# A change to a kernel

A Trainium2 kernel in raw Bass. Each change is traced through the code before it is run; then its result is given, and at the end why.

## The inputs

From the reference program:

~~~python
kernel_name = 'mk_conv_preact_d2_conv_nhwc384_r4_37ca4e'
~~~

The reference program's inputs, by name, type and shape:

~~~text
x: float32 [32, 56, 56, 96]
L0_conv_qkv_w: float32 [288, 96]
L0_conv_qkv_b: float32 [288]
L0_conv_proj_w: float32 [96, 96]
L0_conv_proj_b: float32 [96]
L0_conv_rel_table: float32 [169, 12]
~~~

## The kernel

This version passes the check below. Parts that the changes do not touch are left out, as marked.

~~~python
from contextlib import ExitStack
import numpy as np
import concourse.bass as bass
from concourse import mybir
F32 = mybir.dt.float32
BF16 = mybir.dt.bfloat16
ALU = mybir.AluOpType
ACT = mybir.ActivationFunctionType
AX = mybir.AxisListType
IMAGES, SIDE, C = 32, 56, 96
WIN, SHIFT, HEADS = 7, 3, 12
L = WIN * WIN
D = C // HEADS
UNITS = SIDE // WIN
PAIRS = SIDE // WIN // 2
STEPS = UNITS * PAIRS
TOK = UNITS * L
HQ = 4
HG = HEADS // HQ
HP = HEADS // 2
HALF = HEADS // 2 * L
SC = HEADS * L
VC = 2 * (D + 1)
GRP = 3
EPS = 1e-5
TINY = 1e-36
ROWS2 = 2 * SIDE
TILES = 4
GROUPS = SIDE // (2 * TILES)
GTOK = TILES * ROWS2
ALL_UNITS = IMAGES * UNITS
ALL_STEPS = IMAGES * STEPS
ALL_GROUPS = IMAGES * GROUPS
LOADS = UNITS
LOAD_AT, FILL_AT, STATS_AT, HIGH_AT, LOW_AT = -74, -46, -45, -24, -22
QK_AT, V_AT, O_AT, TURN_O_AT, PROJ_AT, X1_AT, X1_STATS_AT = -11, 0, 6, 7, 8, 9, 11
STAGE_AT = -6
Y_AT, WIDE_AT, DEEP_AT, RATIO_AT, OUT_AT, STORE_AT = 45, 46, 47, 48, 49, 50
NORM1 = dict(aggr=-17, mean=-16, dev=-15, var=-15, root=-14, scale=-13, bias=-13, fold=-12, fold_v=-2)
NORM2 = dict(aggr=38, mean=39, dev=40, var=40, root=41, scale=42, bias=42, fold=43)
FIRST_SLOT, END_SLOT = LOAD_AT, STEPS * (IMAGES - 1) + 4 * GROUPS + STORE_AT
K_ID, K_ROLL, K_BAND, K_GRP = 0, 128, 240, 336
K_MASK = 432
K_HALF = K_MASK + 4 * L
K_WIDE = K_HALF + 2
K_COUNT = K_WIDE + ROWS2
K_N = K_COUNT + ROWS2
def shape_constants():
    k = np.zeros((128, K_N), np.float32)
    k[:, K_ID:K_ID + 128] = np.eye(128)
    for j in range(2 * SIDE):
        k[j // SIDE * SIDE + (j % SIDE + SHIFT) % SIDE, K_ROLL + j] = 1
    for c in range(C):
        k[max(0, c - 10):min(C, c + 10), K_BAND + c] = 1
        k[c // GRP * GRP:(c // GRP + 1) * GRP, K_GRP + c] = 1.0 / GRP
    place = (np.arange(SIDE) + SHIFT) % SIDE
    near = (np.abs(place[:, None] - place[None, :]) <= 2).astype(np.float32)
    for h in range(2):
        rows = slice(SIDE * h, SIDE * h + SIDE)
        k[rows, K_WIDE + SIDE * h:K_WIDE + SIDE * h + SIDE] = near
        k[rows, K_COUNT + SIDE * h:K_COUNT + SIDE * h + SIDE] = near * near.sum(0)[None, :]
    t = np.arange(L)
    region = [t // WIN >= WIN - SHIFT, t % WIN >= WIN - SHIFT]
    for last_row in range(2):
        for last_col in range(2):
            for w in range(2):
                cut = np.zeros((L, L), bool)
                if last_row:
                    cut |= region[0][:, None] != region[0][None, :]
                if last_col and w == 1:
                    cut |= region[1][:, None] != region[1][None, :]
                at = K_MASK + (2 * last_row + last_col) * L
                k[64 * w:64 * w + L, at:at + L] = np.where(cut, -100.0, 0.0)
    for h in range(2):
        k[64 * h:64 * h + L, K_HALF + h] = 1
    return k
def units(s, at):
    k = s - at
    return [k // 4] if k % 4 == 0 and 0 <= k // 4 < ALL_UNITS else []
def images(s, at):
    k = s - at
    return [k // STEPS] if k % STEPS == 0 and 0 <= k // STEPS < IMAGES else []
def group_of(k):
    m, v = divmod(k - Y_AT // 4, UNITS)
    return GROUPS * m + v if 0 <= m < IMAGES and v < GROUPS else None
def groups(s, at):
    k = s - at
    if k % 4:
        return []
    g = group_of(k // 4 + Y_AT // 4)
    return [] if g is None else [g]
def steps(j):
    return [j] if 0 <= j < ALL_STEPS else []
def build(nc, x, wT, bias_row, pT, pb_row, flipped, consts, out):
    ctx = ExitStack()
    with ctx:
        def sb(name, shape, dt=F32):
            return ctx.enter_context(nc.sbuf_tensor(name, shape, dt))
        def psum(name, shape):
            return ctx.enter_context(nc.psum_tensor(name, shape, F32))
        def signal(name):
            return ctx.enter_context(nc.semaphore(name))
        K = sb("K", [128, K_N])
        ident = K[:, K_ID:K_ID + 128]
# ... lines 105 to 110 left out
        WT = sb("WT", [C + 1, 3 * C])
        W32 = sb("W32", [C + 1, 3 * C])
        WH = sb("WH", [C + 1, 3 * C], BF16)
        WL = sb("WL", [C + 1, 3 * C], BF16)
        PT = sb("PT", [C + 1, C])
        DG = sb("DG", [C + 1, C])
        table = [sb(f"table{i}", [128, SC]) for i in range(4)]
        tok_in = [sb(f"tok_in{i}", [2 * SIDE, 4, C]) for i in range(LOADS)]
        X = [sb(f"X{i}", [C, UNITS * TOK]) for i in range(2)]
        XH = sb("XH", [C + 1, UNITS * TOK + 16], BF16)
        XL = sb("XL", [C + 1, UNITS * TOK + 16], BF16)
        qn = [[sb(f"qn{p}{i}", [C, 2 * TOK], BF16) for i in range(2)] for p in "hl"]
        kn = [[sb(f"kn{p}{i}", [C, 2 * TOK], BF16) for i in range(2)] for p in "hl"]
        QS = [sb(f"QS{i}", [128, HG, 2 * TOK + 16], BF16) for i in range(2)]
        KS = sb("KS", [128, HG, 2 * TOK], BF16)
        KE = [sb(f"KE{i}", [128, HEADS, 2 * TOK], BF16) for i in range(2)]
        V = [sb(f"V{i}", [128, UNITS, HP, 2, D + 1]) for i in range(2)]
        T = [sb(f"T{i}", [128, HEADS, 64]) for i in range(4)]
        MX = [sb(f"MX{i}", [128, HEADS]) for i in range(4)]
        P32 = [sb(f"P32{i}", [128, HEADS, L]) for i in range(3)]
        bias_raw = P32[0][:, :, :].rearrange("p h k -> p (h k)").rearrange("p (k h) -> p k h", h=HEADS)
        rden = sb("rden", [128, PAIRS * HEADS])
        O = [sb(f"O{i}", [128, PAIRS, C]) for i in range(2)]
        OT = sb("OT", [C + 1, TOK])
        X1 = [sb(f"X1{i}", [C + 1, SIDE, SIDE]) for i in range(2)]
        Y = sb("Y", [ROWS2, TILES, C])
        SQ = sb("SQ", [ROWS2, TILES, C])
        wsq = sb("wsq", [C, GTOK])
        wy2 = sb("wy2", [C, GTOK])
        rd = sb("rd", [ROWS2, TILES * C])
        dent = sb("dent", [ROWS2, TILES * C])
        numt = sb("numt", [ROWS2, TILES * C])
        tok_out = [sb(f"tok_out{i}", [ROWS2, TILES, C]) for i in range(2)]
        stats = [sb(f"stats{i}", [C, UNITS, 6]) for i in range(2)]
        mv = [sb(f"mv{i}", [C, 2]) for i in range(2)]
        g = [sb(f"g{i}", [C, 14]) for i in range(2)]
# ... lines 147 to 151 left out
        bankA, bankB, bankC = (psum(f"pM{i}", [128, 512]) for i in range(3))
# ... lines 153 to 161 left out
        stored = [signal(f"stored{i}") for i in range(2)]
        xT_made = signal("xT_made")
        x_kept = signal("x_kept")
# ... lines 165 to 170 left out
        ql_made = signal("ql_made")
        kh_made = signal("kh_made")
        kl_made = signal("kl_made")
# ... lines 174 to 180 left out
        p_made = signal("p_made")
        pv_made = signal("pv_made")
        rden_made = signal("rden_made")
        o_made = signal("o_made")
        oT_made = signal("oT_made")
        o_kept = signal("o_kept")
        proj_made = signal("proj_made")
        x1_made = signal("x1_made")
        x1_stats = signal("x1_stats")
        norm_pe = [signal("norm1_pe"), signal("norm2_pe")]
        norm_dve = [signal("norm1_dve"), signal("norm2_dve")]
        norm_act = [signal("norm1_act"), signal("norm2_act")]
        PE_LINKS, ACT_LINKS, DVE_LINKS = 3, 2, (16, 12)
        y_made = signal("y_made")
        sq_kept = signal("sq_kept")
        y_kept = signal("y_kept")
        wsq_made = signal("wsq_made")
        wsq_kept = signal("wsq_kept")
        wy_made = signal("wy_made")
# ... lines 200 to 209 left out
        def win_order(ap):
            return ap.rearrange("c (w i j) -> c i w j", w=UNITS, i=WIN)
        def image_rows(first, h2, tiles):
            rows = [(first + h2 + 2 * t + SHIFT) % SIDE for t in range(tiles)]
            cut = [t for t in range(1, tiles) if rows[t] < rows[t - 1]]
            edges = [0] + cut + [tiles]
            return [(a, b - a, rows[a]) for a, b in zip(edges[:-1], edges[1:])]
        def unit_runs(u):
            return [(h2, run) for h2 in range(2) for run in image_rows(WIN * u, h2, 4 - h2)]
        def store_runs(v):
            return [(h2, run) for h2 in range(2) for run in image_rows(2 * TILES * v, h2, TILES)]
        def loads_before(U):
            return 16 * sum(len(unit_runs(u % UNITS)) for u in range(U % LOADS, U + 1, LOADS))
        def stores_before(G):
            return 16 + 32 * sum(len(store_runs(k % GROUPS)) for k in range(G % 2, G, 2))
        scores_operands = [KS, QS[0], QS[1], KE[0], KE[1]]
        block = ctx.enter_context(nc.Block())
        @block.sync
        def _(sp):
            def load(U):
                m, u = divmod(U, UNITS)
                if U >= LOADS:
                    sp.wait_ge(xT_made, U - LOADS + 1)
                for h2, (t, n, row) in unit_runs(u):
                    src = x[m][row:row + 2 * n - 1:2, :, :].rearrange("t w c -> w t c")
                    sp.dma_start(tok_in[U % LOADS][SIDE * h2:SIDE * h2 + SIDE, t:t + n, :], src
                                 ).then_inc(loaded[U % LOADS], 16)
            def stage(S):
                b = S % 2
                sp.wait_ge(kl_made, 2 * S + 2)
                if S:
                    sp.wait_ge(staged, 16 * (3 * HG + HQ) * S)
                for r, part in enumerate((0, 0, 1)):
                    for gq in range(HG):
                        sp.dma_start(KS[r:128:4, gq, :], kn[part][b][32 * gq:32 * gq + 32, :]
                                     ).then_inc(k_stacked, 16)
                sp.wait_ge(ql_made, 2 * S + 2)
                if S >= 2:
                    sp.wait_ge(scores_made, 2 * PAIRS * (S - 1))
                for r, part in enumerate((0, 1, 0)):
                    for gq in range(HG):
                        sp.dma_start(QS[b][r:128:4, gq, 0:2 * TOK], qn[part][b][32 * gq:32 * gq + 32, :]
                                     ).then_inc(staged, 16)
                sp.wait_ge(k_stacked, 16 * 3 * HG * (S + 1))
                for i in range(HQ):
                    rows = slice(32 * i, 32 * i + 32)
                    sp.dma_start(KE[b][rows, i::HQ, :], KS[rows, :, :]).then_inc(staged, 16)
            def store(G):
                m, v = divmod(G, GROUPS)
                sp.wait_ge(out_made, G + 1)
                for h2, (t, n, row) in store_runs(v):
                    dst = out[m][row:row + 2 * n - 1:2, :, :].rearrange("t w c -> w t c")
                    at, cut = SIDE * h2, SIDE - SHIFT
                    sp.dma_start(dst[SHIFT:, :, :], tok_out[G % 2][at:at + cut, t:t + n, :]
                                 ).then_inc(stored[G % 2], 16)
                    sp.dma_start(dst[0:SHIFT, :, :], tok_out[G % 2][at + cut:at + SIDE, t:t + n, :]
                                 ).then_inc(stored[G % 2], 16)
            sp.dma_start(K[:, :], consts).then_inc(consts_in, 16)
            for U in range(UNITS):
                load(U)
            sp.dma_start(WT[0:C, :], wT).then_inc(consts_in, 16)
            sp.dma_start(WT[C:C + 1, :], bias_row).then_inc(consts_in, 16)
            sp.dma_start(PT[0:C, :], pT).then_inc(consts_in, 16)
            sp.dma_start(PT[C:C + 1, :], pb_row).then_inc(consts_in, 16)
            for i in range(2):
                sp.dma_start(tok_out[i][0:1, 0, :], pb_row).then_inc(stored[i], 16)
            sp.wait_ge(pool_fills, 1)
            for q in range(L):
                i, j = q // WIN, q % WIN
                src = flipped[WIN - 1 - i:2 * WIN - 1 - i, WIN - 1 - j:2 * WIN - 1 - j, :]
                sp.dma_start(bias_raw[q:q + 65:64, :, :].rearrange("p (i j) h -> p i (j h)", i=WIN),
                             src.rearrange("(o i) j h -> o i (j h)", o=1).broadcast_to([2, WIN, WIN * HEADS])
                             ).then_inc(bias_in, 16)
            sp.wait_ge(dve_fills, len(scores_operands))
            for s in range(FIRST_SLOT, END_SLOT + 1):
                for U in units(s, LOAD_AT):
                    if U >= UNITS:
                        load(U)
                for U in units(s, STAGE_AT - 4):
                    if U % 2:
                        stage(U // 2)
                for G in groups(s, STORE_AT):
                    store(G)
            for i in range(2):
                sp.wait_ge(stored[i], stores_before(ALL_GROUPS + (ALL_GROUPS - i) % 2))
        @block.tensor
        def _(pe):
            def turn_x(U):
                pe.wait_ge(loaded[U % LOADS], loads_before(U))
                k = (4 * U + FILL_AT - 2) // 4
                G = group_of(k)
                if G is not None:
                    pe.wait_ge(y_kept, G + 1)
                elif k >= 0:
                    pe.wait_ge(v_kept, 2 * (k + 1))
                elif U:
                    pe.wait_ge(x_kept, U)
                for t in range(4):
                    n = 2 * SIDE if t < 3 else SIDE
                    mm = pe.transpose(bankA[0:C, 2 * SIDE * t:2 * SIDE * t + n], tok_in[U % LOADS][0:n, t, :],
                                      roll[0:n, 0:n])
                mm.then_inc(xT_made, 1)
            def project(dst, col, u, done):
                xs = slice(TOK * u, TOK * u + TOK)
                pe.matmul(dst[0:C, 0:TOK], WH[:, col:col + C], XH[:, xs], start=True, stop=False)
                pe.matmul(dst[0:C, 0:TOK], WH[:, col:col + C], XL[:, xs], start=False, stop=False)
                pe.matmul(dst[0:C, 0:TOK], WL[:, col:col + C], XH[:, xs], start=False, stop=True
                          ).then_inc(done, 1)
            def qk(U):
                m, u = divmod(U, UNITS)
                if u == 0:
                    pe.wait_ge(norm_dve[0], DVE_LINKS[0] * m + 14)
                pe.wait_ge(xl_made, U + 1)
                if U >= 5:
                    pe.wait_ge(x1_made, U - 4)
                elif U:
                    pe.wait_ge(ql_made, U)
                project(bankB, 0, u, q_made)
                G = group_of(U - 4)
                if G is not None:
                    pe.wait_ge(out_made, G + 1)
                elif U:
                    pe.wait_ge(kl_made, U)
                project(bankC, C, u, k_made)
            def values(U):
                m, u = divmod(U, UNITS)
                if u == 0:
                    pe.wait_ge(norm_dve[0], DVE_LINKS[0] * m + 16)
                pe.wait_ge(xl_made, min(U + 2, ALL_UNITS) if u < UNITS - 1 else U + 1)
                if U >= 2:
                    pe.wait_ge(o_kept, U - 1)
                else:
                    pe.wait_ge(x_kept, U + 12)
                for w in range(2):
                    for p in range(PAIRS):
                        at = TOK * u + L * (2 * p + w)
                        xh, xl = XH[:, at:at + 64], XL[:, at:at + 64]
                        col = (2 * p + w) * C // 2
                        for part, (lhs, rhs) in enumerate(((xh, WH), (xh, WL), (xl, WH))):
                            for h in range(2):
                                wv = rhs[:, 2 * C:3 * C].rearrange("c (a h d) -> c a h d", h=2, d=D)
                                mm = pe.matmul(bankA[64 * h:64 * h + 64, col:col + C // 2], lhs, wv[:, :, h, :],
                                               start=(part == 0), stop=(part == 2))
                mm.then_inc(v_made, 1)
            def scores(j):
                U, p = divmod(j, PAIRS)
                u = U % UNITS
                if j % (2 * PAIRS) == 0:
# ... lines 358 to 360 left out
                Q, E = QS[u // 2 % 2], KE[u // 2 % 2]
                for w in range(2):
                    at = TOK * (u % 2) + L * (2 * p + w)
                    for gq, h0, h1 in ((0, 0, 4), (1, 4, 6), (1, 6, 8), (2, 8, 12)):
                        bank, col = divmod(h0 * L, HALF)
                        mm = pe.matmul(pS[64 * w:64 * w + 64, bank, col:col + (h1 - h0) * L],
                                       Q[:, gq, at:at + 64], E[:, h0:h1, at:at + L], start=True, stop=True)
                mm.then_inc(scores_made, 1)
            def turn_scores(j):
                pe.wait_ge(shifted, j + 1)
                if j:
                    pe.wait_ge(p_made, j)
                for h in range(HP):
                    c, at = divmod(h, HP // 2)
                    mm = pe.transpose(pP[:, c, 128 * at:128 * at + 128], T[j % 4][:, 2 * h:2 * h + 2, :], ident)
                mm.then_inc(turned, 1)
            def times_v(j):
                U, p = divmod(j, PAIRS)
                pe.wait_ge(p_made, j + 1)
                if p == 0:
                    pe.wait_ge(v_kept, 2 * U + 2)
                    if U:
                        pe.wait_ge(o_made, U)
                for h in range(HP):
                    col = VC * (HP * p + h)
                    for w in range(2):
                        mm = pe.matmul(pO[64 * w:64 * w + L, col:col + VC], P32[j % 3][:, 2 * h + w, :],
                                       V[U % 2][:, 2 * p + w, h, :, :], start=True, stop=True)
                mm.then_inc(pv_made, 1)
            def turn_o(U):
                pe.wait_ge(o_made, U + 1)
                if U + 13 < ALL_UNITS:
                    pe.wait_ge(x_kept, U + 14)
                elif group_of(U + 1) is not None:
                    pe.wait_ge(y_kept, group_of(U + 1) + 1)
                elif U + 1 < ALL_UNITS:
                    pe.wait_ge(v_kept, 2 * (U + 2))
                for p in range(PAIRS):
                    mm = pe.transpose(bankA[0:C, 128 * p:128 * p + 128], O[U % 2][:, p, :], ident)
                mm.then_inc(oT_made, 1)
            def project_o(U):
                pe.wait_ge(o_kept, U + 1)
                G = group_of(U + 1)
                if G is not None:
                    pe.wait_ge(dent_made, G + 1)
                elif U + 4 < ALL_UNITS:
                    pe.wait_ge(ql_made, U + 5)
                pe.matmul(bankB[0:C, 0:TOK], PT[:, :], OT[:, :], start=True, stop=True).then_inc(proj_made, 1)
            def norm_mean(m, which):
                pe.wait_ge(norm_dve[which], DVE_LINKS[which] * m + 1)
                wait_for_statistics_bank(m, which, "mean")
                pe.matmul(bankA[0:C, 0:1], group, mv[which][:, 0:1], start=True, stop=True
                          ).then_inc(norm_pe[which], 1)
            def norm_variance(m, which):
                pe.wait_ge(norm_dve[which], DVE_LINKS[which] * m + 4)
                wait_for_statistics_bank(m, which, "var")
                pe.matmul(bankA[0:C, 0:1], group, g[which][:, V2:V2 + 1], start=True, stop=True
                          ).then_inc(norm_pe[which], 1)
            def norm_bias(m, which):
                pe.wait_ge(norm_dve[which], DVE_LINKS[which] * m + 10)
                wait_for_statistics_bank(m, which, "bias")
                if which:
                    pe.matmul(bankA[C:C + 1, 0:C], g[1][:, NB:NB + 1], ident[0:C, 0:C], start=True, stop=True
                              ).then_inc(norm_pe[1], 1)
                else:
                    pe.matmul(bankA[C:C + 1, 0:3 * C], g[0][:, NB:NB + 1], WT[0:C, :], start=True, stop=True
                              ).then_inc(norm_pe[0], 1)
            def wait_for_statistics_bank(m, which, link):
                s = STEPS * m + (NORM1, NORM2)[which][link]
                for U in units(s, V_AT):
                    pe.wait_ge(v_kept, 2 * U + 2)
                for G in groups(s, Y_AT):
                    pe.wait_ge(y_kept, G + 1)
                for U in units(s, FILL_AT):
                    pe.wait_ge(x_kept, U + 1)
                for U in units(s, TURN_O_AT):
                    pe.wait_ge(o_kept, U + 1)
            def wait_for_statistics(s):
                for which, at, reads in ((0, NORM1, (2, 5, 12)), (1, NORM2, (2, 5, 11))):
                    for link, read in zip(("mean", "var", "bias"), reads):
                        for m in images(s - 1, at[link]):
                            pe.wait_ge(norm_dve[which], DVE_LINKS[which] * m + read)
            def normalise(G):
                m, v = divmod(G, GROUPS)
                if v == 0:
                    pe.wait_ge(norm_dve[1], DVE_LINKS[1] * m + 12)
                k = (STEPS * m + 4 * v + Y_AT) // 4
                if k < ALL_UNITS:
                    pe.wait_ge(v_kept, 2 * (k + 1))
                elif k - 2 < ALL_UNITS:
                    pe.wait_ge(o_kept, k - 1)
                else:
                    pe.wait_ge(y_kept, G)
                for t in range(TILES):
                    row = 2 * (TILES * v + t)
                    mm = pe.matmul(bankA[0:ROWS2, C * t:C * t + C], X1[m % 2][:, row:row + 2, :], DG[:, :],
                                   start=True, stop=True)
                mm.then_inc(y_made, 1)
            def wide_squares(G):
                k = STEPS * (G // GROUPS) // 4 + G % GROUPS + Y_AT // 4
                pe.wait_ge(sq_kept, G + 1)
                if k + 3 < ALL_UNITS:
                    pe.wait_ge(ql_made, k + 4)
                elif k - 2 < ALL_UNITS:
                    pe.wait_ge(x1_made, k - 1)
                else:
                    pe.wait_ge(dent_made, G)
                for t in range(TILES):
                    mm = pe.matmul(bankB[0:C, ROWS2 * t:ROWS2 * t + ROWS2], SQ[:, t, :], wide_count,
                                   start=True, stop=True)
                mm.then_inc(wsq_made, 1)
            def wide_y(G):
                k = STEPS * (G // GROUPS) // 4 + G % GROUPS + Y_AT // 4
                pe.wait_ge(y_kept, G + 1)
                if k + 3 < ALL_UNITS:
                    pe.wait_ge(kl_made, k + 4)
                else:
                    pe.wait_ge(out_made, G)
                for t in range(TILES):
                    mm = pe.matmul(bankC[0:C, ROWS2 * t:ROWS2 * t + ROWS2], Y[:, t, :], wide,
                                   start=True, stop=True)
                mm.then_inc(wy_made, 1)
            def deep_squares(G):
                pe.wait_ge(wsq_kept, G + 1)
                for t in range(TILES):
                    mm = pe.matmul(bankB[0:ROWS2, C * t:C * t + C], wsq[:, ROWS2 * t:ROWS2 * t + ROWS2], band,
                                   start=True, stop=True)
                mm.then_inc(den_made, 1)
            def deep_y(G):
                pe.wait_ge(wy2_kept, G + 1)
                for t in range(TILES):
                    mm = pe.matmul(bankC[0:ROWS2, C * t:C * t + C], wy2[:, ROWS2 * t:ROWS2 * t + ROWS2], band,
                                   start=True, stop=True)
                mm.then_inc(num_made, 1)
            def turn_x1(G):
                m, v = divmod(G, GROUPS)
                pe.wait_ge(numt_made, G + 1)
                for t in range(TILES):
                    row = 2 * (TILES * v + t)
                    mm = pe.matmul(bankC[0:ROWS2, C * t:C * t + C], X1[m % 2][0:C, row:row + 2, :],
                                   ident[0:C, 0:C], start=True, stop=True)
                mm.then_inc(x1T_made, 1)
            pe.wait_ge(consts_in, 16 * 5)
            pe.wait_ge(dve_fills, len(scores_operands) + 1)
            for s in range(FIRST_SLOT, END_SLOT + 1):
                for j in steps(s + 1):
                    scores(j)
                for j in steps(s - 3):
                    times_v(j)
                wait_for_statistics(s)
                for U in units(s, V_AT):
                    values(U)
                for G in groups(s, Y_AT):
                    normalise(G)
                for U in units(s, FILL_AT):
                    turn_x(U)
                for U in units(s, TURN_O_AT):
# ... lines 518 to 540 left out
        def _(act):
            act.preload_act_table_set("natural_log_exp_and_others")
            def keep_x(U):
                m, u = divmod(U, UNITS)
                act.wait_ge(xT_made, U + 1)
                if U >= 2 * UNITS:
                    act.wait_ge(x1_made, U - 2 * UNITS + 1)
                src = bankA[0:C, 0:TOK].rearrange("c (i w j) -> c i w j", i=WIN, w=UNITS)
                act.activation(win_order(X[m % 2][:, TOK * u:TOK * u + TOK]), src, ACT.Copy).then_inc(x_kept, 1)
            def high_qk(U):
                b, s = U // 2 % 2, slice(TOK * (U % 2), TOK * (U % 2) + TOK)
                act.wait_ge(q_made, U + 1)
                if U >= 4:
                    act.wait_ge(staged, 16 * (3 * HG + HQ) * (U // 2 - 1))
                act.activation(qn[0][b][:, s], bankB[0:C, 0:TOK], ACT.Copy).then_inc(qh_made, 1)
                act.wait_ge(k_made, U + 1)
                act.activation(kn[0][b][:, s], bankC[0:C, 0:TOK], ACT.Copy).then_inc(kh_made, 1)
            def keep_v(U):
                act.wait_ge(v_made, U + 1)
                if U >= 2:
                    act.wait_ge(pv_made, PAIRS * (U - 1))
                for h in range(2):
                    ps = slice(64 * h, 64 * h + L)
                    act.activation(V[U % 2][ps, :, :, h, 0:D],
                                   bankA[ps, 0:PAIRS * C].rearrange("p (w a d) -> p w a d", w=UNITS, d=D), ACT.Copy
                                   ).then_inc(v_kept, 1)
            def exponentials(j):
                act.wait_ge(turned, j + 1)
                if j >= 3:
                    act.wait_ge(pv_made, j - 2)
                src = pP[:, :, 0:6 * 64].rearrange("p c (a q) -> p c a q", q=64)[:, :, :, 0:L]
                act.activation(P32[j % 3][:, :, :].rearrange("p (c a) q -> p c a q", c=2), src, ACT.Exp
                               ).then_inc(p_made, 1)
            def keep_o(U):
                act.wait_ge(oT_made, U + 1)
                if U:
                    act.wait_ge(proj_made, U)
                src = bankA[0:C, :].rearrange("c (a q) -> c a q", q=64)[:, :, 0:L]
                act.activation(OT[0:C, :].rearrange("c (a q) -> c a q", q=L), src, ACT.Copy
                               ).then_inc(o_kept, 1)
            def norm_root(m, which):
                gw = g[which]
                act.wait_ge(norm_dve[which], DVE_LINKS[which] * m + 5)
                act.activation(gw[:, LN:LN + 1], gw[:, VE:VE + 1], ACT.Ln).then_inc(norm_act[which], 1)
                act.wait_ge(norm_act[which], ACT_LINKS * m + 1)
                act.activation(gw[:, R0:R0 + 1], gw[:, LN:LN + 1], ACT.Exp, scale=-0.5).then_inc(norm_act[which], 1)
            def keep_y(G):
                src = bankA[0:ROWS2, 0:TILES * C].rearrange("p (t c) -> p t c", c=C)
                act.wait_ge(y_made, G + 1)
                if G:
                    act.wait_ge(wsq_made, G)
                act.activation(SQ[:, :, :], src, ACT.Square).then_inc(sq_kept, 1)
                if G:
                    act.wait_ge(wy_made, G)
                act.activation(Y[:, :, :], src, ACT.Copy).then_inc(y_kept, 1)
            def keep_wide(G):
                act.wait_ge(wsq_made, G + 1)
                if G:
                    act.wait_ge(den_made, G)
                act.activation(wsq[:, :], bankB[0:C, 0:GTOK], ACT.Copy).then_inc(wsq_kept, 1)
                act.wait_ge(wy_made, G + 1)
                if G:
                    act.wait_ge(num_made, G)
                act.activation(wy2[:, :], bankC[0:C, 0:GTOK], ACT.Square).then_inc(wy2_kept, 1)
            def invert(G):
                act.wait_ge(den_made, G + 1)
                if G:
                    act.wait_ge(numt_made, G)
                act.activation(rd[:, :], bankB[0:ROWS2, 0:TILES * C], ACT.Ln, bias=tiny[0:ROWS2, 0:1]
                               ).then_inc(ln_made, 1)
                act.wait_ge(ln_made, G + 1)
                act.activation(rd[:, :], rd[:, :], ACT.Exp, scale=-1.0).then_inc(rd_made, 1)
            act.wait_ge(ones_ended, 1)
            act.wait_ge(dve_setup, 1)
# ... lines 615 to 636 left out
        def _(dve):
            def add_bias(j):
                U, p = divmod(j, PAIRS)
                dve.wait_ge(scores_made, j + 1)
                if j >= 4:
                    dve.wait_ge(turned, j - 3)
                tab = table[2 * (U % UNITS == UNITS - 1) + (p == PAIRS - 1)]
                dve.tensor_tensor(T[j % 4][:, :, 0:L].rearrange("p (b h) k -> p b h k", b=2),
                                  pS[:, :, 0:HALF].rearrange("p b (h k) -> p b h k", k=L),
                                  tab[:, :].rearrange("p (b h k) -> p b h k", b=2, k=L), ALU.add
                                  ).then_inc(biased, 1)
            def maximum(j):
                dve.wait_ge(biased, j + 1)
                dve.tensor_reduce(MX[j % 4][:, :], T[j % 4][:, :, 0:L],
                                  AX.X, ALU.max).then_inc(maxed, 1)
            def low_q(U):
                b, s = U // 2 % 2, slice(TOK * (U % 2), TOK * (U % 2) + TOK)
                dve.wait_ge(qh_made, U + 1)
                dve.tensor_tensor(qn[1][b][:, s], bankB[0:C, 0:TOK], qn[0][b][:, s], ALU.subtract
                                  ).then_inc(ql_made, 1)
            def low_k(U):
                b, s = U // 2 % 2, slice(TOK * (U % 2), TOK * (U % 2) + TOK)
                dve.wait_ge(kh_made, U + 1)
                dve.tensor_tensor(kn[1][b][:, s], bankC[0:C, 0:TOK], kn[0][b][:, s], ALU.subtract
                                  ).then_inc(kl_made, 1)
            got = pO[:, 0:PAIRS * HP * VC].rearrange("p (a d) -> p a d", d=D + 1)
            def invert_sums(U):
                dve.wait_ge(pv_made, PAIRS * U + PAIRS)
                if U:
                    dve.wait_ge(o_made, U)
                dve.reciprocal(rden[:, :], got[:, :, D]).then_inc(rden_made, 1)
            def divide_o(U):
                dve.wait_ge(rden_made, U + 1)
                if U >= 2:
                    dve.wait_ge(oT_made, U - 1)
                dve.tensor_tensor(O[U % 2][:, :, :].rearrange("p a (h d) -> p (a h) d", d=D), got[:, :, 0:D],
                                  rden[:, :].unsqueeze(2).broadcast_to([128, PAIRS * HEADS, D]), ALU.mult
                                  ).then_inc(o_made, 1)
            def add_residual(U):
                m, u = divmod(U, UNITS)
                dve.wait_ge(proj_made, U + 1)
                if m >= 2:
                    dve.wait_ge(x1T_made, GROUPS * (m - 2) + min(u, GROUPS - 1) + 1)
                dst = X1[m % 2][0:C, WIN * u:WIN * u + WIN, :].rearrange("c i (w j) -> c i w j", j=WIN)
                src = bankB[0:C, 0:TOK].rearrange("c (w i j) -> c i w j", w=UNITS, i=WIN)
                dve.tensor_tensor(dst, src, win_order(X[m % 2][:, TOK * u:TOK * u + TOK]), ALU.add
                                  ).then_inc(x1_made, 1)
            def stats_of_x1(U):
                m, u = divmod(U, UNITS)
                dve.wait_ge(x1_made, U + 1)
                dve.bn_stats(stats[1][:, u, :],
                             X1[m % 2][0:C, WIN * u:WIN * u + WIN, :].rearrange("c i w -> c (i w)")
                             ).then_inc(x1_stats, 1)
            def stats_of_x(U):
                m, u = divmod(U, UNITS)
                dve.wait_ge(x_kept, U + 1)
                dve.bn_stats(stats[0][:, u, :], X[m % 2][:, TOK * u:TOK * u + TOK]).then_inc(x_stats, 1)
            def norm_link(m, which, k, ins):
                ins.then_inc(norm_dve[which], 1)
                dve.wait_ge(norm_dve[which], DVE_LINKS[which] * m + k)
            def norm_mean(m, which):
                dve.wait_ge((x_stats, x1_stats)[which], UNITS * (m + 1))
                norm_link(m, which, 1, dve.bn_aggr(mv[which][:, :], stats[which][:, :, :].rearrange("c u s -> c (u s)")))
            def norm_deviation(m, which):
                gw, mw = g[which], mv[which]
                dve.wait_ge(norm_pe[which], PE_LINKS * m + 1)
                norm_link(m, which, 2, dve.tensor_copy(gw[:, MEAN:MEAN + 1], bankA[0:C, 0:1]))
                norm_link(m, which, 3, dve.tensor_tensor(gw[:, DEV:DEV + 1], mw[:, 0:1], gw[:, MEAN:MEAN + 1],
                                                         ALU.subtract))
                norm_link(m, which, 4, dve.scalar_tensor_tensor(
                    out=gw[:, V2:V2 + 1], in0=gw[:, DEV:DEV + 1], scalar=gw[:, DEV:DEV + 1], in1=mw[:, 1:2],
                    op0=ALU.mult, op1=ALU.add))
            def norm_variance(m, which):
                dve.wait_ge(norm_pe[which], PE_LINKS * m + 2)
                norm_link(m, which, 5, dve.tensor_scalar(g[which][:, VE:VE + 1], bankA[0:C, 0:1], EPS,
                                                         None, ALU.add))
            def norm_scale(m, which):
                gw = g[which]
                def col(i):
                    return gw[:, i:i + 1]
# ... lines 717 to 725 left out
            def fold_qk(m):
                qk = slice(0, 2 * C)
                dve.wait_ge(norm_pe[0], PE_LINKS * m + 3)
                norm_link(m, 0, 12, dve.tensor_tensor(W32[C:C + 1, :], bankA[C:C + 1, 0:3 * C], WT[C:C + 1, :],
                                                      ALU.add))
                if m:
                    dve.wait_ge(k_made, UNITS * m)
                norm_link(m, 0, 13, dve.tensor_copy(WH[:, qk], W32[:, qk]))
                norm_link(m, 0, 14, dve.tensor_tensor(WL[:, qk], W32[:, qk], WH[:, qk], ALU.subtract))
            def fold_v(m):
                of_v = slice(2 * C, 3 * C)
                if m:
                    dve.wait_ge(v_made, UNITS * m)
                norm_link(m, 0, 15, dve.tensor_copy(WH[:, of_v], W32[:, of_v]))
                norm_link(m, 0, 16, dve.tensor_tensor(WL[:, of_v], W32[:, of_v], WH[:, of_v], ALU.subtract))
            def fold_norm2(m):
                dve.wait_ge(norm_pe[1], PE_LINKS * m + 3)
                if m:
                    dve.wait_ge(y_made, GROUPS * m)
                norm_link(m, 1, 11, dve.tensor_copy(DG[C:C + 1, :], bankA[C:C + 1, 0:C]))
                norm_link(m, 1, 12, dve.tensor_scalar(DG[0:C, :], ident[0:C, 0:C], g[1][:, RS:RS + 1], None, ALU.mult))
            def scale_squares(G):
                dve.wait_ge(rd_made, G + 1)
                if G:
                    dve.wait_ge(ratio_made, G)
                dve.scalar_tensor_tensor(out=dent[:, :], in0=bankB[0:ROWS2, 0:TILES * C], scalar=TINY,
                                         in1=rd[:, :], op0=ALU.add, op1=ALU.mult).then_inc(dent_made, 1)
            def scale_boxes(G):
                dve.wait_ge(num_made, G + 1)
                if G:
                    dve.wait_ge(out_made, G)
                dve.scalar_tensor_tensor(out=numt[:, :], in0=bankC[0:ROWS2, 0:TILES * C], scalar=TINY,
                                         in1=rd[:, :], op0=ALU.add, op1=ALU.mult).then_inc(numt_made, 1)
            def ratio(G):
                dve.wait_ge(dent_made, G + 1)
                dve.wait_ge(numt_made, G + 1)
                dve.scalar_tensor_tensor(out=numt[:, :], in0=dent[:, :], scalar=-2.0, in1=numt[:, :],
                                         op0=ALU.add, op1=ALU.mult).then_inc(ratio_made, 1)
            def result(G):
                dve.wait_ge(x1T_made, G + 1)
                dve.wait_ge(ratio_made, G + 1)
                dve.wait_ge(stored[G % 2], stores_before(G))
                dve.tensor_tensor(tok_out[G % 2][:, :, :].rearrange("p t c -> p (t c)"),
                                  bankC[0:ROWS2, 0:TILES * C], numt[:, :], ALU.subtract).then_inc(out_made, 1)
            def setup_link(k, ins):
                ins.then_inc(dve_setup, 1)
                dve.wait_ge(dve_setup, k)
            def make_tables():
                dve.wait_ge(bias_in, 16 * L)
                setup_link(5, dve.tensor_copy(table[0][:, :].rearrange("p (h k) -> p h k", h=HEADS),
                                              bias_raw[:, :, :].rearrange("p k h -> p h k")))
                for i, t in enumerate((3, 2, 1, 0)):
                    mask = K[:, K_MASK + L * t:K_MASK + L * t + L].unsqueeze(1).broadcast_to([128, HEADS, L])
                    setup_link(6 + i, dve.tensor_tensor(
                        table[t][:, :].rearrange("p (h k) -> p h k", h=HEADS),
                        table[0][:, :].rearrange("p (h k) -> p h k", h=HEADS), mask, ALU.add))
            for t in scores_operands:
                dve.memset(t[tuple([slice(None)] * len(t.shape))], 0.0).then_inc(dve_fills, 1)
            dve.memset(pO[:, :], 1.0).then_inc(dve_fills, 1)
            dve.wait_ge(consts_in, 16 * 5)
# ... lines 786 to 846 left out
        def _(pool):
            def high_x(U):
                m, u = divmod(U, UNITS)
                s = slice(TOK * u, TOK * u + TOK)
                pool.wait_ge(x_kept, U + 1)
                if m:
                    pool.wait_ge(v_made, U - UNITS + 1)
                pool.tensor_copy(XH[0:C, s], X[m % 2][:, s]).then_inc(xh_made, 1)
            def low_x(U):
                m, u = divmod(U, UNITS)
                s = slice(TOK * u, TOK * u + TOK)
                pool.wait_ge(xh_made, U + 1)
                pool.tensor_tensor(XL[0:C, s], X[m % 2][:, s], XH[0:C, s], ALU.subtract).then_inc(xl_made, 1)
            def shift(j):
                pool.wait_ge(maxed, j + 1)
                t = T[j % 4][:, :, 0:L]
                pool.tensor_tensor(t, t, MX[j % 4][:, :].unsqueeze(2).broadcast_to([128, HEADS, L]),
                                   ALU.subtract).then_inc(shifted, 1)
            zero = [P32[0], XL, V[0], V[1], T[0], T[1], T[2], T[3], O[0], O[1]]
            one = [XH, OT, X1[0], X1[1]]
            for t in zero:
                pool.memset(t[tuple([slice(None)] * len(t.shape))], 0.0).then_inc(pool_fills, 1)
            for t in one:
                pool.memset(t[tuple([slice(None)] * len(t.shape))], 1.0).then_inc(pool_fills, 1)
            pool.wait_ge(pool_fills, len(zero) + len(one))
            pool.memset(XH[0:C, UNITS * TOK:], 0.0).then_inc(ones_ended, 1)
            for s in range(FIRST_SLOT, END_SLOT + 1):
                for j in steps(s + 1):
                    shift(j)
                for U in units(s, HIGH_AT):
                    high_x(U)
                for U in units(s, LOW_AT):
                    low_x(U)
def kernel(x, L0_conv_qkv_w, L0_conv_qkv_b, L0_conv_proj_w, L0_conv_proj_b, L0_conv_rel_table):
    import concourse.bacc as bacc
    from concourse.bass_utils import run_bass_kernel_spmd
    side = 2 * WIN - 1
    arrays = {
        "x": np.ascontiguousarray(x),
        "wT": np.ascontiguousarray(np.asarray(L0_conv_qkv_w).T),
        "bias_row": np.ascontiguousarray(np.asarray(L0_conv_qkv_b).reshape(1, 3 * C)),
        "pT": np.ascontiguousarray(np.asarray(L0_conv_proj_w).T),
        "pb_row": np.ascontiguousarray(np.asarray(L0_conv_proj_b).reshape(1, C)),
        "flipped": np.ascontiguousarray(np.asarray(L0_conv_rel_table).reshape(side, side, HEADS)[::-1, ::-1]),
        "consts": shape_constants(),
    }
    nc = bacc.Bacc("TRN2", target_bir_lowering=False, num_devices=1)
    args = [nc.dram_tensor(k, a.shape, mybir.dt.from_np(a.dtype), kind="ExternalInput").ap()
            for k, a in arrays.items()]
    out = nc.dram_tensor("out", (IMAGES, SIDE, SIDE, C), F32, kind="ExternalOutput").ap()
    build(nc, *args, out)
    r = run_bass_kernel_spmd(nc, [arrays], core_ids=[0])
    return r.results[0]["out"]
~~~

## The check

Each version is built for the chip and then run in the instruction-level simulator with its race detector on. The run must end, and the outputs must be finite and agree with the reference within bounds. A version can fail by a data race, a semaphore race, a deadlock, NaN or inf, wrong values, a read of memory that it has not written, or a refusal by the build. The simulator fills memory that was never written with NaN and refuses most reads of bytes that still belong to an earlier tile.

## Change 1, to the kernel above

~~~diff
--- before.py
+++ after.py
@@ -26,17 +26,19 @@
 TINY = 1e-36
 ROWS2 = 2 * SIDE
 TILES = 4
+PW = SIDE + 4
 GROUPS = SIDE // (2 * TILES)
 GTOK = TILES * ROWS2
 ALL_UNITS = IMAGES * UNITS
 ALL_STEPS = IMAGES * STEPS
 ALL_GROUPS = IMAGES * GROUPS
 LOADS = UNITS
-LOAD_AT, FILL_AT, STATS_AT, HIGH_AT, LOW_AT = -74, -46, -45, -24, -22
-QK_AT, V_AT, O_AT, TURN_O_AT, PROJ_AT, X1_AT, X1_STATS_AT = -11, 0, 6, 7, 8, 9, 11
-STAGE_AT = -6
+LOAD_AT, FILL_AT, STATS_AT, HIGH_AT, LOW_AT = -78, -50, -49, -28, -26
+QK_AT, V_AT, O_AT, TURN_O_AT, PROJ_AT, X1_AT, X1_STATS_AT = -15, 0, 6, 7, 8, 9, 11
+STAGE_AT = -10
+QK_AHEAD, X_AHEAD = (1 - QK_AT) // 4, (2 - FILL_AT) // 4
 Y_AT, WIDE_AT, DEEP_AT, RATIO_AT, OUT_AT, STORE_AT = 45, 46, 47, 48, 49, 50
-NORM1 = dict(aggr=-17, mean=-16, dev=-15, var=-15, root=-14, scale=-13, bias=-13, fold=-12, fold_v=-2)
+NORM1 = dict(aggr=-21, mean=-20, dev=-19, var=-19, root=-18, scale=-17, bias=-17, fold=-16, fold_v=-2)
 NORM2 = dict(aggr=38, mean=39, dev=40, var=40, root=41, scale=42, bias=42, fold=43)
 FIRST_SLOT, END_SLOT = LOAD_AT, STEPS * (IMAGES - 1) + 4 * GROUPS + STORE_AT
 K_ID, K_ROLL, K_BAND, K_GRP = 0, 128, 240, 336
@@ -53,7 +55,7 @@
     for c in range(C):
         k[max(0, c - 10):min(C, c + 10), K_BAND + c] = 1
         k[c // GRP * GRP:(c // GRP + 1) * GRP, K_GRP + c] = 1.0 / GRP
-    place = (np.arange(SIDE) + SHIFT) % SIDE
+    place = np.arange(SIDE)
     near = (np.abs(place[:, None] - place[None, :]) <= 2).astype(np.float32)
     for h in range(2):
         rows = slice(SIDE * h, SIDE * h + SIDE)
@@ -132,7 +134,7 @@
         rden = sb("rden", [128, PAIRS * HEADS])
         O = [sb(f"O{i}", [128, PAIRS, C]) for i in range(2)]
         OT = sb("OT", [C + 1, TOK])
-        X1 = [sb(f"X1{i}", [C + 1, SIDE, SIDE]) for i in range(2)]
+        X1 = [sb(f"X1{i}", [C + 1, SIDE, PW]) for i in range(2)]
         Y = sb("Y", [ROWS2, TILES, C])
         SQ = sb("SQ", [ROWS2, TILES, C])
         wsq = sb("wsq", [C, GTOK])
@@ -187,6 +189,7 @@
         proj_made = signal("proj_made")
         x1_made = signal("x1_made")
         x1_stats = signal("x1_stats")
+        wrapped = signal("wrapped")
         norm_pe = [signal("norm1_pe"), signal("norm2_pe")]
         norm_dve = [signal("norm1_dve"), signal("norm2_dve")]
         norm_act = [signal("norm1_act"), signal("norm2_act")]
@@ -221,7 +224,7 @@
         def loads_before(U):
             return 16 * sum(len(unit_runs(u % UNITS)) for u in range(U % LOADS, U + 1, LOADS))
         def stores_before(G):
-            return 16 + 32 * sum(len(store_runs(k % GROUPS)) for k in range(G % 2, G, 2))
+            return 16 + 16 * sum(len(store_runs(k % GROUPS)) for k in range(G % 2, G, 2))
         scores_operands = [KS, QS[0], QS[1], KE[0], KE[1]]
         block = ctx.enter_context(nc.Block())
         @block.sync
@@ -259,10 +262,7 @@
                 sp.wait_ge(out_made, G + 1)
                 for h2, (t, n, row) in store_runs(v):
                     dst = out[m][row:row + 2 * n - 1:2, :, :].rearrange("t w c -> w t c")
-                    at, cut = SIDE * h2, SIDE - SHIFT
-                    sp.dma_start(dst[SHIFT:, :, :], tok_out[G % 2][at:at + cut, t:t + n, :]
-                                 ).then_inc(stored[G % 2], 16)
-                    sp.dma_start(dst[0:SHIFT, :, :], tok_out[G % 2][at + cut:at + SIDE, t:t + n, :]
+                    sp.dma_start(dst, tok_out[G % 2][SIDE * h2:SIDE * h2 + SIDE, t:t + n, :]
                                  ).then_inc(stored[G % 2], 16)
             sp.dma_start(K[:, :], consts).then_inc(consts_in, 16)
             for U in range(UNITS):
@@ -296,7 +296,7 @@
         def _(pe):
             def turn_x(U):
                 pe.wait_ge(loaded[U % LOADS], loads_before(U))
-                k = (4 * U + FILL_AT - 2) // 4
+                k = U - X_AHEAD
                 G = group_of(k)
                 if G is not None:
                     pe.wait_ge(y_kept, G + 1)
@@ -320,12 +320,12 @@
                 if u == 0:
                     pe.wait_ge(norm_dve[0], DVE_LINKS[0] * m + 14)
                 pe.wait_ge(xl_made, U + 1)
-                if U >= 5:
-                    pe.wait_ge(x1_made, U - 4)
+                if U >= QK_AHEAD + 2:
+                    pe.wait_ge(x1_made, U - QK_AHEAD - 1)
                 elif U:
                     pe.wait_ge(ql_made, U)
                 project(bankB, 0, u, q_made)
-                G = group_of(U - 4)
+                G = group_of(U - QK_AHEAD - 1)
                 if G is not None:
                     pe.wait_ge(out_made, G + 1)
                 elif U:
@@ -339,7 +339,7 @@
                 if U >= 2:
                     pe.wait_ge(o_kept, U - 1)
                 else:
-                    pe.wait_ge(x_kept, U + 12)
+                    pe.wait_ge(x_kept, U + X_AHEAD)
                 for w in range(2):
                     for p in range(PAIRS):
                         at = TOK * u + L * (2 * p + w)
@@ -389,8 +389,8 @@
                 mm.then_inc(pv_made, 1)
             def turn_o(U):
                 pe.wait_ge(o_made, U + 1)
-                if U + 13 < ALL_UNITS:
-                    pe.wait_ge(x_kept, U + 14)
+                if U + 1 + X_AHEAD < ALL_UNITS:
+                    pe.wait_ge(x_kept, U + 2 + X_AHEAD)
                 elif group_of(U + 1) is not None:
                     pe.wait_ge(y_kept, group_of(U + 1) + 1)
                 elif U + 1 < ALL_UNITS:
@@ -403,8 +403,8 @@
                 G = group_of(U + 1)
                 if G is not None:
                     pe.wait_ge(dent_made, G + 1)
-                elif U + 4 < ALL_UNITS:
-                    pe.wait_ge(ql_made, U + 5)
+                elif U + 1 + QK_AHEAD < ALL_UNITS:
+                    pe.wait_ge(ql_made, U + 2 + QK_AHEAD)
                 pe.matmul(bankB[0:C, 0:TOK], PT[:, :], OT[:, :], start=True, stop=True).then_inc(proj_made, 1)
             def norm_mean(m, which):
                 pe.wait_ge(norm_dve[which], DVE_LINKS[which] * m + 1)
@@ -444,6 +444,7 @@
                 m, v = divmod(G, GROUPS)
                 if v == 0:
                     pe.wait_ge(norm_dve[1], DVE_LINKS[1] * m + 12)
+                    pe.wait_ge(wrapped, UNITS * (m + 1))
                 k = (STEPS * m + 4 * v + Y_AT) // 4
                 if k < ALL_UNITS:
                     pe.wait_ge(v_kept, 2 * (k + 1))
@@ -453,14 +454,14 @@
                     pe.wait_ge(y_kept, G)
                 for t in range(TILES):
                     row = 2 * (TILES * v + t)
-                    mm = pe.matmul(bankA[0:ROWS2, C * t:C * t + C], X1[m % 2][:, row:row + 2, :], DG[:, :],
+                    mm = pe.matmul(bankA[0:ROWS2, C * t:C * t + C], X1[m % 2][:, row:row + 2, 0:SIDE], DG[:, :],
                                    start=True, stop=True)
                 mm.then_inc(y_made, 1)
             def wide_squares(G):
                 k = STEPS * (G // GROUPS) // 4 + G % GROUPS + Y_AT // 4
                 pe.wait_ge(sq_kept, G + 1)
-                if k + 3 < ALL_UNITS:
-                    pe.wait_ge(ql_made, k + 4)
+                if k + QK_AHEAD < ALL_UNITS:
+                    pe.wait_ge(ql_made, k + QK_AHEAD + 1)
                 elif k - 2 < ALL_UNITS:
                     pe.wait_ge(x1_made, k - 1)
                 else:
@@ -472,8 +473,8 @@
             def wide_y(G):
                 k = STEPS * (G // GROUPS) // 4 + G % GROUPS + Y_AT // 4
                 pe.wait_ge(y_kept, G + 1)
-                if k + 3 < ALL_UNITS:
-                    pe.wait_ge(kl_made, k + 4)
+                if k + QK_AHEAD < ALL_UNITS:
+                    pe.wait_ge(kl_made, k + QK_AHEAD + 1)
                 else:
                     pe.wait_ge(out_made, G)
                 for t in range(TILES):
@@ -497,8 +498,8 @@
                 pe.wait_ge(numt_made, G + 1)
                 for t in range(TILES):
                     row = 2 * (TILES * v + t)
-                    mm = pe.matmul(bankC[0:ROWS2, C * t:C * t + C], X1[m % 2][0:C, row:row + 2, :],
-                                   ident[0:C, 0:C], start=True, stop=True)
+                    mm = pe.transpose(bankC[0:ROWS2, C * t:C * t + C], X1[m % 2][0:C, row:row + 2, 0:SIDE],
+                                      ident[0:C, 0:C])
                 mm.then_inc(x1T_made, 1)
             pe.wait_ge(consts_in, 16 * 5)
             pe.wait_ge(dve_fills, len(scores_operands) + 1)
@@ -677,15 +678,14 @@
                 dve.wait_ge(proj_made, U + 1)
                 if m >= 2:
                     dve.wait_ge(x1T_made, GROUPS * (m - 2) + min(u, GROUPS - 1) + 1)
-                dst = X1[m % 2][0:C, WIN * u:WIN * u + WIN, :].rearrange("c i (w j) -> c i w j", j=WIN)
+                dst = X1[m % 2][0:C, WIN * u:WIN * u + WIN, SHIFT:SHIFT + SIDE].rearrange("c i (w j) -> c i w j", j=WIN)
                 src = bankB[0:C, 0:TOK].rearrange("c (w i j) -> c i w j", w=UNITS, i=WIN)
                 dve.tensor_tensor(dst, src, win_order(X[m % 2][:, TOK * u:TOK * u + TOK]), ALU.add
                                   ).then_inc(x1_made, 1)
             def stats_of_x1(U):
                 m, u = divmod(U, UNITS)
                 dve.wait_ge(x1_made, U + 1)
-                dve.bn_stats(stats[1][:, u, :],
-                             X1[m % 2][0:C, WIN * u:WIN * u + WIN, :].rearrange("c i w -> c (i w)")
+                dve.bn_stats(stats[1][:, u, :], X1[m % 2][0:C, WIN * u:WIN * u + WIN, SHIFT:SHIFT + SIDE]
                              ).then_inc(x1_stats, 1)
             def stats_of_x(U):
                 m, u = divmod(U, UNITS)
@@ -857,6 +857,12 @@
                 s = slice(TOK * u, TOK * u + TOK)
                 pool.wait_ge(xh_made, U + 1)
                 pool.tensor_tensor(XL[0:C, s], X[m % 2][:, s], XH[0:C, s], ALU.subtract).then_inc(xl_made, 1)
+            def wrap(U):
+                m, u = divmod(U, UNITS)
+                rows = slice(WIN * u, WIN * u + WIN)
+                pool.wait_ge(x1_made, U + 1)
+                pool.tensor_copy(X1[m % 2][0:C, rows, 0:SHIFT], X1[m % 2][0:C, rows, SIDE:SIDE + SHIFT]
+                                 ).then_inc(wrapped, 1)
             def shift(j):
                 pool.wait_ge(maxed, j + 1)
                 t = T[j % 4][:, :, 0:L]
@@ -877,6 +883,8 @@
                     high_x(U)
                 for U in units(s, LOW_AT):
                     low_x(U)
+                for U in units(s, X1_AT):
+                    wrap(U)
 def kernel(x, L0_conv_qkv_w, L0_conv_qkv_b, L0_conv_proj_w, L0_conv_proj_b, L0_conv_rel_table):
     import concourse.bacc as bacc
     from concourse.bass_utils import run_bass_kernel_spmd
~~~

### Trace

1. Hunks in order.
 - Constants: `PW = 60`. LOAD/FILL/STATS/HIGH/LOW, QK, STAGE and NORM1 (except `fold_v`) move 4 slots earlier. `QK_AHEAD = (1+15)//4 = 4`, `X_AHEAD = (2+50)//4 = 13`.
 - `place` becomes the natural column order, which alters K_WIDE and K_COUNT.
 - X1 becomes [97, 56, 60]; new semaphore `wrapped`.
 - `stores_before` and `store`: one DMA per run instead of two.
 - PE waits in turn_x, qk, values, turn_o, project_o, wide_squares and wide_y use the two new names.
 - `normalise` waits `wrapped` and reads columns 0:56; turn_x1 does the same read, as a transpose.
 - add_residual and stats_of_x1 use columns 3:59, the latter with a three-dimensional operand.
 - Pool gains `wrap(U)` at X1_AT.

2. Column meaning. `roll` places token (j+3)%56 at shifted column j. add_residual stores shifted column j at buffer column j+3, so original columns 3..55 sit at 3..55, and originals 0..2 (j=53..55) sit at 56..58. `wrap` copies `SIDE:SIDE+SHIFT` = 56..58 to 0..2. Columns 0:56 are then the original order, and `place = arange` matches. Column 59 is never read after its memset. Row C, all ones, comes from the Pool memset over the whole of X1, and wrap touches only 0:C, so columns 0..2 of that row remain 1.

3. Store. tok_out partition 56*h2+w is now original w, and dst is `t w c -> w t c`, [56, n, 96] on both sides, the shape the load uses. Each run increments by 16; `16 + 16 * sum(...)` counts the initial pb_row DMA plus one per run. The result and final waits use the same function, so the counts agree. The row order still comes from `store_runs`.

4. Formulas against the old literals. With old slots the names give 3 and 12, reproducing U>=5, U-4, U+12, U+13, U+14, U+5 and k+4. New slots: qk(U) at 4U-15. Its bankB predecessor is x1 of unit U-6 at 4(U-6)+9 = 4U-15, awaited as x1_made U-5. Its bankC predecessor is the group with k=U-5, out at 4k+5 = 4U-15. Both have the old relation.

5. bankA. turn_x(U) at 4U-50 with k=U-13 is 4k+2; it waits on values(k) at 4k or normalise at 4k+1. values(0) waits x_kept 13: unit 12 fills at -2. turn_o(U) at 4U+7 waits x_kept U+15: unit U+14 fills at 4U+6. These chains close.

6. Tail, 256 units. qk(255) is at slot 1005. At k=252, wide_squares (slot 1010) takes the branch x1_made 251, unit 250 at slot 1009, the last bankB user. project_o(251) has group_of(252) = image 30, v=1, so dent_made applies; U=250 waits ql_made 256. turn_o(242): k=243, image 29, v=0, y_kept. turn_o(249): k=250 gives v=7, None, so v_kept 502, values(250) at slot 1000 before 1003. No uncovered case at the end.

7. Do moved NORM1 links now meet other users of bankA? For image M=m+2 they fall at 32m+43 (aggr) to 32m+48 (fold). NORM2 fold of m is also at 32m+43. Its bankA row was written by norm_bias at 42, and PE at slot 43 waits `norm_dve[1]` 12m+11 before any new bankA write. NORM1 mean writes at 44. aggr needs unit 8M+7, filled at PE slot 32m+42, which waits on nothing from slot 43. norm_variance at 45 meets normalise v=0 and waits y_kept through `groups(s, Y_AT)`. All phases mod 4 are kept. The slot loops of PE (partly), ACT and DVE are left out; no claim rests on their inner order beyond those kept phases.

8. Weights. fold_qk(M) at 32M-16 waits k_made 8M; qk(8M-1) is at 32M-19. The scale for the next image rewrites W32 at 32M+15, after fold_v(M) at 32M-2. Closed by the one DVE queue and the links.

9. Buffers running earlier. keep_x(U) at 4U-50 waits x1_made U-15, unit U-16, slot 4U-55: five slots remain. high_x(U) at 4U-28 waits values(U-8), slot 4U-32. The 64-wide reads spill 15 columns into unit u+1, whose overwriter waits for a still later v_made. load(U) at 4U-78 waits turn_x(U-8) at 4U-82. stage(S) at 8S-10 waits scores_made 8(S-1); the last, j=8S-9, is issued by PE at slot 8S-10, first in that slot. KE and QS writes follow this wait, and KS waits on `staged`. No cycle appears.

10. wrap ordering. Read after write: `wait_ge(x1_made, U + 1)`. PE reads: normalise v=0 waits `wrapped` 8(m+1); the last wrap of m is in Pool slot 32m+37, normalise at 32m+45, and turn_x1 is later on PE. Overwrite at image m+2: add_residual waits x1T_made up to min(u,6)+1; rows 7u..7u+6 lie in groups up to (7u+6)//8 <= min(u,6). wrap(U) of m+2 follows x1_made, so it also follows those PE reads. The next write of columns 56..58 after wrap's read is ordered through wrapped, PE, x1T_made and DVE. stats_of_x1 beside wrap shares only reads; wrap writes columns 0..2, which stats does not touch.

11. Does wrap stall Pool into a cycle? It waits at slot 4U+9 for x1 of slot 4U+9. That x1 needs shift(4U+3) at Pool slot 4U+2 and ql of unit U+5, whose low_x is at 4U-6. Both precede it. The last wrap, slot 1029, is below END_SLOT 1070.

12. wrap is SBUF to SBUF on GpSimd, source and destination disjoint, 96 partitions. turn_x1's transpose takes [96, 2, 56] as data and a 96-square identity, output [112, 96] fp32, the four tiles together 1536 bytes in one bank. `T[j % 4][:, 2 * h:2 * h + 2, :]` is already a three-dimensional transpose source; only the row step 60 is new. The Trainium skill's PSUM page says an fp32 transpose writes its input dtype and bits matter only for accumulation; nothing accumulates here.

13. bn_stats now reads [96, 7, 56] with step 60 and writes [96, 6]. The elements and their even/odd order equal the old 392-run, since 56 is even. Whether the builder accepts it, or reads it as seven groups, is not shown; the Trainium skill does not say. This remains open.

14. Space. Printed SBUF tensors total about 204,520 bytes per partition after adding 1,792 for X1. The Trainium skill's SBUF page gives about 208 KiB, 212,992 bytes, usable. Over 8 KB is left for the few omitted lines.

15. Weighing. Slot shifts, counts and column order all close. The riskiest new access is the PE read of columns 0..2 written by Pool, closed by `pe.wait_ge(wrapped, UNITS * (m + 1))`. The remaining doubt is the three-dimensional bn_stats operand, which could bring a refusal. The forecast is a pass.

Verdict before the run: it passes the check (chance of passing: 80 in 100).

### Result

The version was refused by the build.

~~~text
AssertionError: matmul: the stationary operand (lhsT) lowers to [[3360, 97], [60, 2], [1, 56]], which must be a [K, M] pattern with exactly one free dimension (got 3 dims including the partition dim); slice or rearrange lhsT so its free dims merge (the compiler back end: "RHS AP can only have one free dimension")
  line 905, in kernel: build(nc, *args, out)
  line 295, in build: @block.tensor
  line 515, in _: normalise(G)
  line 457, in normalise: mm = pe.matmul(bankA[0:ROWS2, C * t:C * t + C], X1[m % 2][:, row:row + 2, 0:SIDE], DG[:, :],
~~~

## Trying a fix

The build stops in `normalise`, called for `G`, at the first matmul on X1. Its stationary operand `X1[m % 2][:, row:row + 2, 0:SIDE]` lowers to [3360, 97], [60, 2], [1, 56]: two free dimensions. The line `X1 = [sb(f"X1{i}", [C + 1, SIDE, PW])` set this off: at the old pitch of 56 two rows merged into one run of 112; at 60 they cannot. `turn_x1` takes the same slice. A repair must give each stationary operand one free dimension. Separate rows, with the present packing of 112 output rows kept, would need output partition 56, not a 32-aligned start. One run of 60 + 56 = 116 columns keeps the padding and wrap; image row two then starts at partition 60. So `ROWS2`, the two near matrices and the store must follow that.

~~~diff
--- before.py
+++ after.py
@@ -25,7 +25,7 @@
 EPS = 1e-5
 TINY = 1e-36
-ROWS2 = 2 * SIDE
 TILES = 4
 PW = SIDE + 4
+ROWS2 = PW + SIDE
 GROUPS = SIDE // (2 * TILES)
 GTOK = TILES * ROWS2
@@ -59,7 +59,7 @@
     near = (np.abs(place[:, None] - place[None, :]) <= 2).astype(np.float32)
     for h in range(2):
-        rows = slice(SIDE * h, SIDE * h + SIDE)
-        k[rows, K_WIDE + SIDE * h:K_WIDE + SIDE * h + SIDE] = near
-        k[rows, K_COUNT + SIDE * h:K_COUNT + SIDE * h + SIDE] = near * near.sum(0)[None, :]
+        rows = slice(PW * h, PW * h + SIDE)
+        k[rows, K_WIDE + PW * h:K_WIDE + PW * h + SIDE] = near
+        k[rows, K_COUNT + PW * h:K_COUNT + PW * h + SIDE] = near * near.sum(0)[None, :]
     t = np.arange(L)
     region = [t // WIN >= WIN - SHIFT, t % WIN >= WIN - SHIFT]
@@ -263,5 +263,5 @@
                 for h2, (t, n, row) in store_runs(v):
                     dst = out[m][row:row + 2 * n - 1:2, :, :].rearrange("t w c -> w t c")
-                    sp.dma_start(dst, tok_out[G % 2][SIDE * h2:SIDE * h2 + SIDE, t:t + n, :]
+                    sp.dma_start(dst, tok_out[G % 2][PW * h2:PW * h2 + SIDE, t:t + n, :]
                                  ).then_inc(stored[G % 2], 16)
             sp.dma_start(K[:, :], consts).then_inc(consts_in, 16)
@@ -455,5 +455,6 @@
                 for t in range(TILES):
                     row = 2 * (TILES * v + t)
-                    mm = pe.matmul(bankA[0:ROWS2, C * t:C * t + C], X1[m % 2][:, row:row + 2, 0:SIDE], DG[:, :],
+                    pair = X1[m % 2][:, row:row + 2, :].rearrange("c i w -> c (i w)")[:, 0:ROWS2]
+                    mm = pe.matmul(bankA[0:ROWS2, C * t:C * t + C], pair, DG[:, :],
                                    start=True, stop=True)
                 mm.then_inc(y_made, 1)
@@ -499,6 +500,6 @@
                 for t in range(TILES):
                     row = 2 * (TILES * v + t)
-                    mm = pe.transpose(bankC[0:ROWS2, C * t:C * t + C], X1[m % 2][0:C, row:row + 2, 0:SIDE],
-                                      ident[0:C, 0:C])
+                    pair = X1[m % 2][0:C, row:row + 2, :].rearrange("c i w -> c (i w)")[:, 0:ROWS2]
+                    mm = pe.transpose(bankC[0:ROWS2, C * t:C * t + C], pair, ident[0:C, 0:C])
                 mm.then_inc(x1T_made, 1)
             pe.wait_ge(consts_in, 16 * 5)
~~~

Both operands become one run of 116 columns. The bank rows hold 4 * 116 = 464 values, below 512, and SBUF grows by 160 bytes. The four gap partitions hold written, finite data; their zero rows and columns in the near matrices keep them out of the result. The left-out views `wide` and `wide_count` likely use `ROWS2`; fixed sizes would break them. The three-dimensional `bn_stats` operand, built later, may still be refused, which is the larger doubt. Chance of passing: 60 in 100.

The patched version passed the check.

The patch cures the fault and adds no order. The run bears out the guess, marked likely, that the left-out `wide` views follow `ROWS2`, and the check took the three-dimensional `bn_stats` operand; the patched version was not run on a chip. It keeps the padding, `wrap` and the single store, and gives up four idle partitions. Another place to mend is `add_residual`, writing dense rows in original order with several DVE writes.

## Why change 1 failed

The rule is the builder's, and it quotes the compiler back end for it: a matmul's stationary operand may have a single free dimension. Before the change, `X1[m % 2][:, row:row + 2, :]` kept it without any line saying so, because the slice took every column of each row, and the rows lay end to end.

On a chip. The build refuses this version, so no program exists and nothing reaches a chip.

The trace in hindsight. Step 12 went wrong by omission. It checked the operands of `wrap` and `turn_x1`, but never the stationary operand of `normalise`, which step 1 had listed. For the transpose it argued that `T[j % 4][:, 2 * h:2 * h + 2, :]` is already three-dimensional and "only the row step 60 is new". T is [128, HEADS, 64] and the slice takes all 64, so it merges to 128 contiguous elements. The old X1 slice merged in the same way. The new step was the whole difference, and it was waved through. Step 6 also has a slip with no part in the refusal: `group_of(251)` is image 30, v=0, so `project_o(250)` takes the first branch and waits `dent_made` 211, not `ql_made` 256.

The printed code shows this: every printed stationary operand of the passing kernel, such as `XH[:, at:at + 64]`, `Q[:, gq, at:at + 64]` and `SQ[:, t, :]`, merges to one free dimension. Change 1 brought in the only two printed ones that do not, both slices of X1; in `turn_x1` it is the data of the transpose.

Step 13 left the strided `bn_stats` operand open, and the refused build stopped before settling it. The patched version keeps that operand as change 1 wrote it and passes, so the check accepts it and the results stay within bounds.

To carry over. When a buffer read as a matmul's stationary operand gets a padded row pitch or a narrower column slice, work out the steps and counts it lowers to. Several rows of more than one column each merge into the one allowed free dimension only if the row step equals the number of columns taken times the step between them.
